# A change to a kernel

A Trainium2 kernel in raw Bass. Each change is traced through the code before it is run; then its result is given, and at the end why.

## The inputs

From the reference program:

~~~python
kernel_name = 'mk_adj_resnorm_d1_adj_r2_491d62'
_drawn_inputs = setup_inputs
def setup_inputs(seed: int=0):
    np.random.seed(seed)
    _w = jnp.asarray
    def _rec_inputs():
        import jax
        import jax.numpy as jnp
        _gk = jax.random.key(seed)
        x = -1.394e-06 + 0.9999 * jax.random.normal(jax.random.fold_in(_gk, 1), (8192, 256), jnp.float32)
        _w = (1.0 + jnp.arange(8192, dtype=jnp.float32)) ** (-0.5)
        _w = _w / _w.mean()
        _pij = jnp.clip(0.000244141 * _w[:, None] * _w[None, :], 0.0, 1.0)
        _a = jax.random.uniform(jax.random.fold_in(_gk, 2), (8192, 8192)) < _pij
        adj = _a.astype(jnp.int32)
        return (x, adj)
    x, adj = _rec_inputs()
    def _L0_gnn_setup():
        import jax, jax.numpy as jnp
        import numpy as np
        N = 4096
        IN_F = 256
        OUT_F = 256
        ALPHA = 0.2
        NEG_BIG = -9000000000000000.0
        key = jax.random.key(seed)
        k1, k2, k3, k4 = jax.random.split(key, 4)
        adjacency = jax.random.randint(k1, (N, N), 0, 2, dtype=jnp.int32)
        features = jax.random.normal(k2, (N, IN_F), dtype=jnp.float32)
        W = jax.random.normal(k3, (IN_F, OUT_F), dtype=jnp.float32) * (1.0 / np.sqrt(IN_F))
        attn = jax.random.normal(k4, (2 * OUT_F, 1), dtype=jnp.float32) * 0.05
        return {'adjacency': adjacency, 'features': features, 'W': W, 'attn': attn}
    _L0_gnn_all = _L0_gnn_setup()
    _L0_gnn_in = {k: v for k, v in _L0_gnn_all.items() if k in ('W', 'attn')}
    del _L0_gnn_all
    return {'x': x, 'adj': adj, 'L0_gnn_W': _L0_gnn_in['W'], 'L0_gnn_attn': _L0_gnn_in['attn']}
def setup_inputs(seed=0):
    import zlib
    import numpy as np
    out = dict(_drawn_inputs(seed))
    spreads = {}
    factors = {}
    for name, (base, spread) in spreads.items():
        noise = np.random.default_rng([zlib.crc32(name.encode()), seed]).standard_normal(out[name].shape)
        drawn = base * np.exp(spread * noise) if base else spread * noise
        out[name] = jnp.asarray(drawn.astype(out[name].dtype))
    for name, factor in factors.items():
        out[name] = (out[name] * factor).astype(out[name].dtype)
    return out
~~~

## The kernel

This version passes the check below. Parts that the changes do not touch are left out, as marked.

~~~python
from contextlib import ExitStack
import math
import numpy as np
import concourse.bass as bass
from concourse import mybir
F32 = mybir.dt.float32
I32 = mybir.dt.int32
U32 = mybir.dt.uint32
BF16 = mybir.dt.bfloat16
ALU = mybir.AluOpType
ACT = mybir.ActivationFunctionType
AX_X = mybir.AxisListType.X
# ... lines 13 to 17 left out
K = 7
ON_PE = 4
BLOCKS = 16
PKS = 2
# ... lines 22 to 28 left out
def gat_resnorm(nc, x, adj, W, attn, out):
    N, D = x.shape
    T = N // P
    C = D // P
    DA = D + 2
    GROUP = 2
    G = T // GROUP
# ... lines 36 to 45 left out
    out_tiles = out.rearrange("(t p) d -> p t d", p=P)
    haug = nc.dram_tensor("haug", (N + 1, DA), F32).ap()
    s2_row = nc.dram_tensor("s2_row", (T, P), F32).ap()
    haug_groups = haug[0:N, :].rearrange("(g u p) d -> p g u d", p=P, u=GROUP)
    with ExitStack() as ctx:
# ... lines 51 to 60 left out
        def sem(name):
            return ctx.enter_context(nc.semaphore(name))
        X = sb("X", [P, T, D], F32)
# ... lines 64 to 66 left out
        GATH = sb("GATH", [P, RING, K * DA], F32)
# ... lines 68 to 70 left out
        diag = sb("diag", [P, 2, 4, P], F32)
        PART = sb("PART", [P, 2, GROUP, D], F32)
        Y = sb("Y", [P, 2, GROUP, D], F32)
# ... lines 74 to 85 left out
        gate = small(8)
# ... lines 87 to 97 left out
        stats = small(6 * GROUP).rearrange("p (u c) -> p u c", u=GROUP)
        mean_var = small(4 * GROUP).rearrange("p (b u c) -> p b u c", b=2, u=GROUP)
        veps = small(GROUP)
        rstd = small(2 * GROUP).rearrange("p (b u) -> p b u", b=2)
        eps = small(GROUP)
        last_degree = small(1)
        minus_half = small(GROUP)
        gath_flat = GATH[:].rearrange("p r f -> p (r f)")
        HBS = 8
        HB = [gath_flat[:, b * GROUP * DA:(b + 1) * GROUP * DA].rearrange("p (u d) -> p u d", u=GROUP)
              for b in range(HBS)]
        at = HBS * GROUP * DA
        XT = [gath_flat[:, at + b * GROUP * D:at + (b + 1) * GROUP * D] for b in range(2)]
        at += 2 * GROUP * D
        x_sum = gath_flat[:, at:at + GROUP * D].rearrange("p (u d) -> p u d", u=GROUP)
        at += GROUP * D
        W_T_flat = gath_flat[:, at:at + C * D]
        W_T = W_T_flat.rearrange("p (o k) -> p o k", o=C)
# ... lines 116 to 120 left out
        y_flat = Y[:].rearrange("p b u d -> p (b u d)")
# ... lines 122 to 127 left out
        TH = T // 2
# ... lines 129 to 142 left out
        probsT = [diag[:, b, :, :].rearrange("p a b -> p (a b)") for b in range(2)]
        d16_flat = D16[:].rearrange("p k q -> p (k q)")
        heavyT = d16_flat[0:T, 0:2 * P].bitcast(F32)
        before = d16_flat[:, 2 * P:4 * P].bitcast(F32)
# ... lines 147 to 176 left out
        MG = 6
# ... lines 178 to 203 left out
        xT_ps = [ps(f"xT_ps{b}", [P, GROUP * D]) for b in range(2)]
        acc = ps("acc", [P, 2, 512])
# ... lines 206 to 209 left out
        proj = [acc, spare]
# ... lines 211 to 239 left out
        scan_steps = sem("scan_steps")
        gathered = [sem(f"gathered{r}") for r in range(RING)]
        pool_gated = sem("pool_gated")
        logit_steps = sem("logit_steps")
        exp_ready = sem("exp_ready")
        weight_steps = sem("weight_steps")
        diag_ready = sem("diag_ready")
        part_steps = sem("part_steps")
        sum_ready = sem("sum_ready")
        agg_ready = sem("agg_ready")
        elu_ready = sem("elu_ready")
        y_steps = sem("y_steps")
# ... lines 252 to 257 stand in the diff
        first_marked = sem("first_marked")
        bits_steps = sem("bits_steps")
        mid_unpacked = sem("mid_unpacked")
        mid_adj_loaded = sem("mid_adj_loaded")
        mid_spread = sem("mid_spread")
        mid_penalty = sem("mid_penalty")
        mid_half_masked = sem("mid_half_masked")
        mid_masked = sem("mid_masked")
        mid_floored = sem("mid_floored")
        mid_max_steps = sem("mid_max_steps")
        mid_sloped = sem("mid_sloped")
        mid_logged = sem("mid_logged")
        mid_exped = sem("mid_exped")
# ... lines 271 to 335 left out
        def pair_step(j):
            return soft_step(GROUP * j + 1)
        LAST = pair_step(G - 1) + 4
        def softs_at(s):
            return [t for t in range(T) if soft_step(t) == s]
        def pairs_at(s):
            return [j for j in range(G) if pair_step(j) == s]
# ... lines 343 to 367 left out
        PARTS = K - ON_PE
# ... lines 369 to 389 left out
        def _(sp):
            def load_x(i):
                sp.dma_start(X[:, X_CUTS[i]:X_CUTS[i + 1], :], x_tiles[:, X_CUTS[i]:X_CUTS[i + 1], :])\
                    .then_inc(x_loaded[i], 16)
            def load_half(q):
                if q >= 4:
                    sp.wait_ge(counted, q - 3)
                half = (q % 2) * HW
                if q == HALVES - 1:
                    sp.dma_start(ADJ[:, q % 4, 0:QW], adj_tiles[:, T - 1, HW:HW + QW]).then_inc(adj_loaded[q % 4], 16)
                    sp.dma_start(ADJ[:, q % 4, QW:], adj_tiles[:, T - 1, HW + QW:]).then_inc(quarter_loaded, 16)
                    return
                sp.dma_start(ADJ[:, q % 4, :], adj_tiles[:, q // 2, half:half + HW]).then_inc(adj_loaded[q % 4], 16)
            def store(j):
                sp.wait_ge(normed, 2 * (j + 1))
                sp.dma_start(out_tiles[:, GROUP * j:GROUP * (j + 1), :], Y[:, j % 2, :, :])\
                    .then_inc(out_stored[j % 2], 16)
            sp.dma_start(Waug[:, :, 0:D], W.rearrange("(c p) d -> p c d", p=P)).then_inc(params_loaded, 16)
            sp.dma_start(a12_flat, attn.rearrange("(c p) one -> p (c one)", p=P),
                         allow_slow_non_contiguous=True).then_inc(params_loaded, 16)
            load_x(0)
            load_half(0)
            load_half(1)
            load_x(1)
            load_half(2)
            load_half(3)
            load_x(2)
            for q in range(4, HALVES):
                load_half(q)
# ... lines 419 to 429 stand in the diff
            pe.wait_ge(params_loaded, 32)
            pe.wait_ge(ident_ready, 1)
            for o in range(C):
                for k in range(C):
                    done = nc.tensor.transpose(xT_ps[0][:, (o * C + k) * P:(o * C + k + 1) * P],
                                               Waug[:, k, o * P:(o + 1) * P], ident[:])
            done.then_inc(wT_ready, 1)
            pe.wait_ge(wT_copied, 1)
            for k in range(C):
                for o in range(C):
                    done = nc.tensor.matmul(acc[:, 0, 2 * k:2 * k + 2], W_T[:, o, k * P:(k + 1) * P],
                                            a12[:, o, :], start=(o == 0), stop=(o == C - 1))
            done.then_inc(wa_ready, 1)
            pe.wait_ge(waug_ready, 2)
            def transposes(g):
                pe.wait_ge(x_loaded[x_chunk(GROUP * g)], 16)
                if g >= 2:
                    pe.wait_ge(xT_copied, g - 1)
                for u in range(GROUP):
                    for c in range(C):
                        at = (u * C + c) * P
                        done = nc.tensor.transpose(xT_ps[g % 2][:, at:at + P],
                                                   X[:, GROUP * g + u, c * P:(c + 1) * P], ident[:])
                done.then_inc(xT_ready, 1)
            def project(g):
# ... lines 455 to 457 left out
                for u in range(GROUP):
                    for c in range(C):
                        at = (u * C + c) * P
                        done = nc.tensor.matmul(proj[g % 2][:, u, 0:DA], XT[g % 2][:, at:at + P], Waug[:, c, :],
                                                start=(c == 0), stop=(c == C - 1))
                done.then_inc(h_ready, 1)
            def pack(q):
# ... lines 465 to 471 left out
                if half == 0 and s >= PKS:
                    pe.wait_ge(scan_steps, SCAN * (s - PKS) + PLACED)
                if q == 2 * PKS:
                    pe.wait_ge(bits_steps, 1)
                for k in range(BH):
                    if q == HALVES - 1 and k == BH // 2:
                        pe.wait_ge(counted, q + 1)
                    done = nc.tensor.matmul(pk[s % PKS][:], D16[:, k, :],
                                            A16[:, q % 2, k * BW:(k + 1) * BW],
                                            start=(half == 0 and k == 0), stop=(half == 1 and k == BH - 1))
                done.then_inc(packed, 1)
            def slots(t):
                j = t // 2
                pe.wait_ge(diag_ready, t + 1)
                if j >= 2:
                    pe.wait_ge(agg_ready, j - 1)
                for k in range(ON_PE):
                    done = nc.tensor.matmul(acc[:, j % 2, (t % 2) * D:(t % 2 + 1) * D], diag[:, t % 2, k, :],
                                            GATH[:, t % RING, k * DA:k * DA + D],
                                            start=(k == 0), stop=(k == ON_PE - 1))
                done.then_inc(sum_ready, 1)
            transposes(0)
            transposes(1)
            for g in range(G):
                project(g)
                if g + 2 < G:
                    transposes(g + 2)
                for q in range(2 * EARLY):
                    if PACK_AFTER[q] == g:
                        pack(q)
            pe.wait_ge(x_summed, G)
            pe.wait_ge(xT_copied, G)
            for c in range(C):
                for u in range(GROUP):
                    done = nc.tensor.matmul(xT_ps[1][:, c:c + 1], x_sum[:, u, c * P:(c + 1) * P], ones,
                                            start=(u == 0), stop=(u == GROUP - 1))
            done.then_inc(mean_x_ready, 1)
            pe.wait_ge(mean_x_copied, 1)
            for c in range(C):
                done = nc.tensor.matmul(xT_ps[1][0:1, 0:D], mean_x[:, c:c + 1], Waug[:, c, 0:D],
                                        start=(c == 0), stop=(c == C - 1))
            done.then_inc(mean_h_ready, 1)
            pe.wait_ge(h_copied, 2 * G)
            nc.tensor.transpose(xT_ps[0][0:T, 0:P], S12[:, :, 1], ident[:]).then_inc(s2_turned, 1)
            def mid_spread_s2(x):
# ... lines 517 to 525 left out
                for t in range(MW // P):
                    row = c * (MW // P) + t
                    done = nc.tensor.matmul(xT_ps[t // 4][:, (t % 4) * P:(t % 4 + 1) * P],
                                            ident[0:T, row:row + 1].broadcast_to([T, P]), s2T,
                                            start=True, stop=True)
                done.then_inc(mid_spread, 1)
            def mid_turn(x):
# ... lines 533 to 537 left out
                for b in range(2):
                    for u in range(4):
                        at = (b * 4 + u) * P
                        done = nc.tensor.transpose(xT_ps[b][:, u * P:(u + 1) * P], mid_probs[:, at:at + P], ident[:])
                    done.then_inc(mid_turned, 1)
            def mid_sums(x):
# ... lines 544 to 548 left out
                for u in range(MW // P):
                    done = nc.tensor.matmul(mid_acc[:], mid_probsT[u // 4][:, (u % 4) * P:(u % 4 + 1) * P],
                                            X[:, c * (MW // P) + u, :], start=(u == 0), stop=(u == MW // P - 1))
                done.then_inc(mid_summed, 1)
            def mid_turn_agg(r):
# ... lines 554 to 556 left out
                for c in range(C):
                    done = nc.tensor.transpose(xT_ps[0][:, c * P:(c + 1) * P], mid_sum[:, c * P:(c + 1) * P], ident[:])
                done.then_inc(mid_agg_turned, 1)
            def mid_project(r):
                pe.wait_ge(mid_agg_copied, r + 1)
                for c in range(C):
                    done = nc.tensor.matmul(mid_acc[:], mid_aggT[:, c * P:(c + 1) * P], Waug[:, c, 0:D],
                                            start=(c == 0), stop=(c == C - 1))
                done.then_inc(mid_h_ready, 1)
# ... lines 566 to 574 left out
            def mid_list(k):
                pe.wait_ge(mid_marked, k + 1)
                for t in range(MG):
                    done = nc.tensor.matmul(list_ps[:, 2 * P:2 * P + 3], mid_marks[:, t, :], mid_ids[:, k * MG + t, :],
                                            start=(k == 0 and t == 0), stop=(k == MT // MG - 1 and t == MG - 1))
                done.then_inc(mid_listed, 1)
# ... lines 581 to 603 left out
            def list_rows(g, half):
                marks = marks_first if known(g) else marks_later
                pe.wait_ge(onehot_ready, 2 * g + half + 1)
                for t in range(TH):
                    done = nc.tensor.matmul(pk[0][:, 0:3], marks[:, t, :], row_ids[:, half * TH + t, :],
                                            start=(half == 0 and t == 0), stop=(half == 1 and t == TH - 1))
                done.then_inc(onehot_used, 1)
# ... lines 611 to 626 left out
            def dense_round(g, more):
                for n in range(NB + 1):
# ... lines 629 to 631 left out
                    if n < NB:
# ... lines 633 to 636 left out
                        for u in range(TB):
                            at = (n * TB + u) * P
                            done = nc.tensor.transpose(xT_ps[n % 2][:, u * P:(u + 1) * P], probs[:, at:at + P],
                                                       ident[:])
                        done.then_inc(probsT_ready, 1)
                    if n >= 1:
# ... lines 643 to 646 left out
                        for u in range(TB):
                            done = nc.tensor.matmul(acc[:, 0, 0:D], probsT[m % 2][:, u * P:(u + 1) * P],
                                                    X[:, m * TB + u, :], start=(m == 0 and u == 0),
                                                    stop=(m == NB - 1 and u == TB - 1))
                        done.then_inc(dense_sum, 1)
                pe.wait_ge(dense_steps, 9 * g + 3)
                for c in range(C):
                    done = nc.tensor.transpose(xT_ps[0][:, c * P:(c + 1) * P], rows_sum[:, c * P:(c + 1) * P],
                                               ident[:])
                done.then_inc(agg_turned, 1)
                pe.wait_ge(dense_steps, 9 * g + 4)
                for c in range(C):
                    done = nc.tensor.matmul(acc[:, 1, 0:D], aggT[:, c * P:(c + 1) * P], Waug[:, c, 0:D],
                                            start=(c == 0), stop=(c == C - 1))
                done.then_inc(h_sum_ready, 1)
            rounds(pe, heavy_rows(pe), rank_rows, dense_round)
        @block.vector
        def _(dve):
# ... lines 665 to 670 left out
            for k in range(BH):
                dve.tensor_scalar(D16[:, k, :], ident[:], 2.0 ** -k, None, ALU.mult).then_inc(d16_ready, 1)
# ... lines 673 to 675 left out
            for k in range(C):
                dve.tensor_copy(Waug[:, k, D:DA], acc[:, 0, 2 * k:2 * k + 2]).then_inc(waug_ready, 1)
# ... lines 678 to 682 left out
            def copy_h(g):
# ... lines 684 to 686 left out
                dve.tensor_copy(S12[:, GROUP * g:GROUP * (g + 1), :], proj[g % 2][:, :, D:DA]).then_inc(h_copied, 1)
                dve.tensor_copy(HB[g % HBS], proj[g % 2][:, :, 0:DA]).then_inc(h_copied, 1)
            def scan_max(s):
# ... lines 690 to 692 left out
                dve.memset(gate[:, 0:1], 0.0)
# ... lines 694 to 696 left out
            def mark_first(q):
# ... lines 698 to 700 left out
                if q == 1:
                    dve.wait_ge(first_marked, 2)
                    dve.tensor_scalar(degree[:, 0, 1:2], degree[:, 0, 1:2], HALF_SCALE, None, ALU.mult)\
                        .then_inc(first_degree, 1)
            def keep_bits():
                dve.tensor_scalar(first_words, pk[0][:], 2.0 ** (BLOCKS - 1), None, ALU.mult).then_inc(bits_steps, 1)
# ... lines 707 to 720 left out
            def scan_places(s):
                dve.wait_ge(scan_steps, SCAN * s + MAXED)
                dve.memset(gate[:, 1:2], 0.0)
                dve.max_index(places, vals[:, 0:FOUND], pk[s % PKS][:]).then_inc(scan_steps, 1)
            def scan_ids(s):
# ... lines 726 to 729 left out
                dve.tensor_tensor(vals[:, FOUND:], vals[:, 0:FOUND], lead.bitcast(F32), ALU.subtract)\
# ... lines 731 to 735 left out
                dve.scalar_tensor_tensor(out=score.rearrange("p (a b) -> p a b", a=2),
                                         in0=expo.rearrange("p (a b) -> p a b", a=2), scalar=float(BW),
                                         in1=places.unsqueeze(1).broadcast_to([P, 2, FOUND]),
                                         op0=ALU.mult, op1=ALU.subtract).then_inc(scan_steps, 1)
                dve.wait_ge(scan_steps, SCAN * s + 6)
                dve.memset(gate[:, 6:7], 0.0)
                dve.max(best, score).then_inc(scan_steps, 1)
                dve.wait_ge(scan_steps, SCAN * s + 7)
                dve.tensor_scalar(score[:, 0:FOUND], best, -1.0, float(BW * ZERO_BITS), ALU.mult, ALU.add)\
# ... lines 745 to 747 left out
                dve.tensor_scalar(pens[:, r, 1:K], best[:, 1:K], NO_EDGE, NEG_BIG, ALU.is_le, ALU.mult)\
# ... lines 749 to 751 left out
            def soft_logits(t):
# ... lines 753 to 759 left out
                dve.scalar_tensor_tensor(out=lz, in0=z, scalar=SLOPE, in1=z, op0=ALU.mult,
# ... lines 761 to 766 left out
            def soft_weights(t):
# ... lines 768 to 771 left out
                dve.tensor_scalar(weight, expd[:, b, :], rden[:, 0:1], None, ALU.mult).then_inc(weight_steps, 1)
                dve.wait_ge(weight_steps, WEIGHTS * t + 2)
                if t >= 2:
                    dve.wait_ge(sum_ready, t - 1)
                dve.tensor_tensor(diag[:, b, 0:ON_PE, :], ident[:].unsqueeze(1).broadcast_to([P, ON_PE, P]),
                                  weight[:, 0:ON_PE].unsqueeze(2).broadcast_to([P, ON_PE, P]), ALU.mult)\
                    .then_inc(diag_ready, 1)
                part = PART[:, j % 2, b, :]
                for k in range(ON_PE, K):
                    rows = GATH[:, r, k * DA:k * DA + D]
                    if k == ON_PE:
                        dve.tensor_scalar(part, rows, weight[:, k:k + 1], None, ALU.mult).then_inc(part_steps, 1)
                    else:
                        dve.wait_ge(part_steps, PARTS * t + k - ON_PE)
                        dve.scalar_tensor_tensor(out=part, in0=rows, scalar=weight[:, k:k + 1], in1=part,
                                                 op0=ALU.mult, op1=ALU.add).then_inc(part_steps, 1)
            def aggregate(j):
                dve.wait_ge(sum_ready, 2 * j + 2)
                dve.wait_ge(part_steps, PARTS * (2 * j + 2))
                dve.tensor_tensor(PART[:, j % 2, :, :], acc[:, j % 2, :].rearrange("p (u d) -> p u d", u=GROUP),
                                  PART[:, j % 2, :, :], ALU.add).then_inc(agg_ready, 1)
            def residual(j):
                b = j % 2
                dve.wait_ge(elu_ready, j + 1)
                dve.scalar_tensor_tensor(out=Y[:, b, :, :], in0=Y[:, b, :, :], scalar=1.0,
                                         in1=X[:, GROUP * j:GROUP * (j + 1), :], op0=ALU.min, op1=ALU.add)\
                    .then_inc(y_steps, 1)
                dve.wait_ge(y_steps, 4 * j + 1)
                dve.scalar_tensor_tensor(out=Y[:, b, :, :], in0=PART[:, b, :, :], scalar=0.0, in1=Y[:, b, :, :],
                                         op0=ALU.max, op1=ALU.add).then_inc(y_steps, 1)
                dve.wait_ge(y_steps, 4 * j + 2)
                for u in range(GROUP):
                    dve.bn_stats(stats[:, u, :], Y[:, b, u, :]).then_inc(y_steps, 1)
                dve.wait_ge(y_steps, 4 * j + 4)
                if j >= 2:
                    dve.wait_ge(rstd_ready, 2 * (j - 1))
                    dve.wait_ge(normed, 2 * (j - 1))
                dve.memset(gate[:, 2:3], 0.0)
                for u in range(GROUP):
                    dve.bn_aggr(mean_var[:, b, u, :], stats[:, u, :]).then_inc(var_ready, 1)
            def normalise(j):
                b = j % 2
                dve.wait_ge(rstd_ready, 2 * (j + 1))
# ... lines 815 to 820 stand in the diff
            for g in range(G):
                copy_h(g)
                if g + 2 < G:
                    copy_xT(g + 2)
                if g in (2, 4):
                    mark_first(g // 2 - 1)
                for s in range(EARLY):
                    if PACK_AFTER[2 * s + 1] == g:
                        pieces += [(scan_max, s), (scan_places, s), (scan_ids, s)]
                if pieces and g + 1 < G:
                    piece, s = pieces.pop(0)
                    piece(s)
            dve.wait_ge(mean_x_ready, 1)
            dve.tensor_scalar(mean_x, xT_ps[1][:, 0:C], 1.0 / N, None, ALU.mult).then_inc(mean_x_copied, 1)
# ... lines 835 to 845 left out
            def mid_mask(x):
# ... lines 847 to 850 left out
                if c == 0:
                    dve.tensor_scalar(mid_s1_slope, s1, SLOPE, None, ALU.mult).then_inc(mid_s1_ready, 1)
                dve.wait_ge(mid_penalty, x + 1)
                dve.wait_ge(mid_spread, x + 1)
                dve.memset(gate[:, 7:8], 0.0)
                for b in range(2):
                    half = mid_logit[:, b * MW // 2:(b + 1) * MW // 2]
                    done = dve.tensor_tensor_reduce(half, xT_ps[b][:], half, 1.0, -3.0e38, ALU.subtract, ALU.max,
                                                    mid_max[:, b:b + 1])
                    done.then_inc(mid_half_masked if b == 0 else mid_masked, 1)
# ... lines 861 to 871 left out
                dve.scalar_tensor_tensor(out=mid_m[:, x % 2:x % 2 + 1], in0=mid_z, scalar=SLOPE, in1=mid_z,
                                         op0=ALU.mult, op1=ALU.max).then_inc(mid_max_steps, 1)
# ... lines 874 to 877 left out
                dve.tensor_scalar(mid_negm, mid_m[:, x % 2:x % 2 + 1], -1.0, None, ALU.mult).then_inc(mid_max_steps, 1)
                before = x % 2 if c == 0 else (x + 1) % 2
                dve.tensor_tensor(mid_drop, mid_m[:, before:before + 1], mid_m[:, x % 2:x % 2 + 1], ALU.subtract)\
# ... lines 881 to 886 left out
            def mid_add(x):
# ... lines 888 to 896 left out
                else:
                    dve.wait_ge(mid_added, x)
                    dve.wait_ge(mid_den_steps, x)
                    dve.scalar_tensor_tensor(out=mid_sum, in0=mid_sum, scalar=mid_scale[:, b:b + 1], in1=mid_acc[:],
                                             op0=ALU.mult, op1=ALU.add).then_inc(mid_added, 1)
                    dve.scalar_tensor_tensor(out=mid_total, in0=mid_total, scalar=mid_scale[:, b:b + 1],
                                             in1=mid_den[:, b:b + 1], op0=ALU.mult, op1=ALU.add)\
                        .then_inc(mid_den_steps, 1)
            def mid_divide(r):
# ... lines 906 to 911 left out
                dve.tensor_scalar(mid_sum, mid_sum, mid_rden, None, ALU.mult).then_inc(mid_agg_steps, 1)
# ... lines 913 to 918 left out
            def mid_residual(r):
                rows = X[:, 0, :] if r == 0 else mid_y
# ... lines 921 to 924 left out
                dve.scalar_tensor_tensor(out=mid_y, in0=mid_sum, scalar=0.0, in1=rows, op0=ALU.max, op1=ALU.add)\
# ... lines 926 to 930 left out
                dve.bn_stats(mid_stats, mid_y).then_inc(mid_y_steps, 1)
                dve.wait_ge(mid_y_steps, 4 * r + 3)
                dve.memset(gate[:, 4:5], 0.0)
                dve.bn_aggr(mid_mv, mid_stats).then_inc(mid_y_steps, 1)
            def mid_normalise(r):
                dve.wait_ge(mid_rstd_steps, 2 * (r + 1))
                dve.tensor_scalar(mid_y, mid_y, mid_mv[:, 0:1], mid_rstd[:, 0:1], ALU.subtract, ALU.mult)\
                    .then_inc(mid_normed, 1)
            def mid_note():
# ... lines 940 to 945 left out
                dve.scalar_tensor_tensor(out=handled[:, here], in0=degree[:, here, 1], scalar=1.0 / HALF_SCALE,
                                         in1=degree[:, here, 0], op0=ALU.mult, op1=ALU.add).then_inc(mid_noted, 1)
# ... lines 948 to 955 left out
            def mid_rank_rows():
                dve.wait_ge(mid_ranked, 1)
                dve.scalar_tensor_tensor(out=mid_rank, in0=list_ps[:, P:P + T], scalar=1.0, in1=handled,
                                         op0=ALU.add, op1=ALU.mult).then_inc(mid_rank_steps, 1)
# ... lines 960 to 962 left out
                dve.scalar_tensor_tensor(out=handled, in0=mid_rank, scalar=P - 0.5, in1=handled, op0=ALU.is_le,
                                         op1=ALU.mult).then_inc(mid_rank_steps, 1)
                dve.wait_ge(mid_rank_steps, 3)
                dve.wait_ge(first_degree, 1)
                dve.scalar_tensor_tensor(out=handled[:, 0:1], in0=degree[:, 0:1, 1], scalar=1.0 / HALF_SCALE,
                                         in1=degree[:, 0:1, 0], op0=ALU.mult, op1=ALU.add).then_inc(mid_rank_steps, 1)
# ... lines 969 to 972 left out
                dve.tensor_scalar(mid_z, handled[:, 0:1], -float(N), float(N), ALU.mult, ALU.add)\
# ... lines 974 to 984 left out
            def mid_finish_list():
# ... lines 986 to 988 left out
                dve.scalar_tensor_tensor(out=list_id[:, 0:1], in0=listed[:, 0:1], scalar=float(P),
                                         in1=listed[:, 1:2], op0=ALU.mult, op1=ALU.add).then_inc(mid_list_steps, 1)
                dve.wait_ge(mid_list_steps, 2)
                dve.scalar_tensor_tensor(out=list_id[:, 1:2], in0=listed[:, 2:3], scalar=-float(N),
                                         in1=list_id[:, 0:1], op0=ALU.mult, op1=ALU.add).then_inc(mid_list_steps, 1)
# ... lines 994 to 996 left out
                dve.tensor_scalar(mid_next[:, 2:3], list_id[:, 1:2], float(DA // 2), float(DA // 2 * (N + 1) - 1),
                                  ALU.mult, ALU.add).then_inc(mid_list_steps, 1)
                for c in range(MC):
                    dve.tensor_scalar(mid_parts[:, c:c + 1], list_id[:, 1:2], float(MC), float(MC * N + c),
                                      ALU.mult, ALU.add).then_inc(mid_list_steps, 1)
# ... lines 1002 to 1031 left out
            def before_scan(s):
                for j in pairs_at(s - 4):
                    normalise(j)
                for t in softs_at(s - 1):
                    soft_weights(t)
            def after_scan(s):
                for t in softs_at(s):
                    soft_logits(t)
                for j in pairs_at(s - 2):
                    residual(j)
                for j in pairs_at(s - 1):
                    aggregate(j)
# ... lines 1044 to 1055 left out
            dve.scalar_tensor_tensor(out=rank, in0=degree[:, :, 1], scalar=1.0 / HALF_SCALE, in1=degree[:, :, 0],
                                     op0=ALU.mult, op1=ALU.add).then_inc(degrees_summed, 1)
# ... lines 1058 to 1060 left out
            dve.tensor_tensor(heavy[:], heavy[:], handled, ALU.subtract).then_inc(heavy_noted, 1)
            dve.wait_ge(heavy_noted, 1)
            dve.tensor_reduce(heavy_in_row, heavy[:], AX_X, ALU.add).then_inc(heavy_noted, 1)
            soft_logits(T - 3)
            mid_copy_agg(1)
            dve.wait_ge(heavy_total, 1)
            dve.tensor_copy(n_heavy[0:1, :], list_ps[0:1, 3 * P:3 * P + 1]).then_inc(heavy_counted, 1)
            residual(G - 3)
            soft_weights(T - 3)
            mid_copy_h(1)
            soft_logits(T - 2)
            soft_weights(T - 2)
            aggregate(G - 2)
            mid_residual(1)
# ... lines 1075 to 1086 stand in the diff
                dve.wait_ge(ranks_ready, 1)
                dve.scalar_tensor_tensor(out=rank, in0=list_ps[:, P:P + T], scalar=1.0, in1=heavy[:], op0=ALU.add,
                                         op1=ALU.mult).then_inc(rank_steps, 1)
                dve.wait_ge(rank_steps, 1)
                dve.tensor_scalar(rank, rank, -1.0, None, ALU.add).then_inc(rank_ready, 1)
            L = 4 + CH
            def mark_ranks(g, half):
                marks = marks_first if known(g) else marks_later
                if half == 0:
                    dve.wait_ge(rank_ready, g + 1)
                    if known(g):
                        dve.wait_ge(dense_consts, 7)
# ... lines 1099 to 1103 left out
            def finish_list(g):
# ... lines 1105 to 1111 left out
                dve.scalar_tensor_tensor(out=list_id[:, 0:1], in0=listed[:, 0:1], scalar=float(P),
                                         in1=listed[:, 1:2], op0=ALU.mult, op1=ALU.add).then_inc(list_steps, 1)
                dve.wait_ge(list_steps, L * g + 2)
                dve.scalar_tensor_tensor(out=list_id[:, 1:2], in0=listed[:, 2:3], scalar=-float(N),
                                         in1=list_id[:, 0:1], op0=ALU.mult, op1=ALU.add).then_inc(list_steps, 1)
                dve.wait_ge(list_steps, L * g + 3)
                dve.tensor_scalar(next_rows, list_id[:, 1:2], float(N), None, ALU.add).then_inc(list_steps, 1)
                for c in range(CH):
                    dve.tensor_scalar(next_parts[:, c:c + 1], list_id[:, 1:2], float(CH), float(CH * N + c),
                                      ALU.mult, ALU.add).then_inc(list_steps, 1)
            def mask_columns(g, chunks):
                for c in chunks:
                    cols = slice(c * CW, (c + 1) * CW)
                    dve.wait_ge(adj_gathered[c], 16 * g + 16)
                    dve.tensor_scalar(logit[:, cols], rows_adj[:, cols], 0.0, NEG_BIG / SLOPE, ALU.is_le, ALU.mult)\
                        .then_inc(pen_ready, 1)
                    dve.wait_ge(pen_ready, CH * g + c + 1)
                    dve.memset(gate[:, 3:4], 0.0)
                    dve.tensor_tensor_reduce(logit[:, cols], logit[:, cols], s2_all[:, cols], 1.0, -3.0e38,
                                             ALU.add, ALU.max, chunk_max[:, c:c + 1]).then_inc(masked_ready, 1)
            def row_maxima(g):
# ... lines 1133 to 1138 left out
                dve.scalar_tensor_tensor(out=lz[:, 0:1], in0=z[:, 0:1], scalar=SLOPE, in1=z[:, 0:1],
                                         op0=ALU.mult, op1=ALU.max).then_inc(dense_max, 1)
                dve.wait_ge(dense_max, 4 * g + 3)
                dve.tensor_scalar(neg_max[:, 0:1], lz[:, 0:1], -1.0, None, ALU.mult).then_inc(dense_max, 1)
            def make_logits(g, chunks):
                for c in chunks:
# ... lines 1145 to 1147 left out
                    dve.tensor_scalar(slope_z, logit[:, cols], rows_h[:, D:D + 1], SLOPE, ALU.add, ALU.mult)\
# ... lines 1149 to 1152 left out
            def dense_round(g, more):
# ... lines 1154 to 1170 left out
                dve.tensor_scalar(rows_sum, acc[:, 0, 0:D], rden[:, 0:1], None, ALU.mult).then_inc(dense_steps, 1)
                dve.wait_ge(dense_steps, 9 * g + 3)
                dve.memset(gate[:, 4:5], 0.0).then_inc(sum_taken, 1)
# ... lines 1174 to 1179 left out
                dve.tensor_copy(rows_sum, acc[:, 1, 0:D]).then_inc(dense_steps, 1)
                dve.wait_ge(dense_steps, 9 * g + 5)
                dve.wait_ge(x_gathered, 16 * g + 16)
                dve.scalar_tensor_tensor(out=rows_y, in0=rows_sum, scalar=0.0, in1=rows_x, op0=ALU.max,
                                         op1=ALU.add).then_inc(dense_steps, 1)
                with more():
                    make_logits(g + 1, [1])
                dve.wait_ge(dense_steps, 9 * g + 6)
                dve.wait_ge(dense_exp, g + 1)
                dve.scalar_tensor_tensor(out=rows_y, in0=rows_e, scalar=1.0, in1=rows_y, op0=ALU.min,
                                         op1=ALU.add).then_inc(dense_steps, 1)
                dve.wait_ge(dense_steps, 9 * g + 7)
                dve.bn_stats(stats[:, 0, :], rows_y).then_inc(dense_steps, 1)
# ... lines 1193 to 1199 stand in the diff
                mark_ranks(0, 0)
                mark_ranks(0, 1)
                finish_list(0)
                dve.wait_ge(s2_loaded, 16)
                mask_columns(0, range(CH))
                row_maxima(0)
                make_logits(0, [0])
                make_logits(0, [1])
            rounds(dve, heavy_rows(dve), first, dense_round)
        @block.scalar
        def _(act):
            def count(q):
# ... lines 1212 to 1224 left out
            def soft_exp(t):
# ... lines 1226 to 1229 left out
                act.activation(expd[:, b, :], logits[:, b, :], ACT.Exp, bias=neg_max[:, b:b + 1],
                               accum_out=den[:, b:b + 1]).then_inc(exp_ready, 1)
            def elu_exp(j):
                b = j % 2
                act.wait_ge(agg_ready, j + 1)
                if j < 2:
                    act.wait_ge(extras_stored, 32)
                    act.wait_ge(mean_h_ready, 1)
                else:
                    act.wait_ge(out_stored[b], 16 * (j // 2))
                act.activation(Y[:, b, :, :], PART[:, b, :, :], ACT.Exp).then_inc(elu_ready, 1)
# ... lines 1241 to 1254 left out
            def mid_exp(x):
# ... lines 1256 to 1263 left out
                act.activation(mid_probs, mid_logit, ACT.Exp, bias=mid_negm, accum_out=mid_den[:, b:b + 1])\
                    .then_inc(mid_exped, 1)
                act.activation(mid_scale[:, b:b + 1], mid_drop, ACT.Exp).then_inc(mid_scaled, 1)
# ... lines 1267 to 1270 left out
            def mid_elu_exp(r):
                act.wait_ge(mid_h_copied, r + 1)
                act.activation(mid_e, mid_sum, ACT.Exp).then_inc(mid_elu, 1)
# ... lines 1274 to 1288 left out
                count(q)
            for s in range(EARLY, T):
                count(2 * s)
                for x in chunk_at(s - 2):
                    mid_penalise(x)
                count(2 * s + 1)
                for t in softs_at(s - 1):
                    soft_exp(t)
                for j in pairs_at(s - 2):
                    elu_exp(j)
                mid_pieces(s)
            soft_exp(T - 3)
            mid_elu_exp(1)
# ... lines 1302 to 1308 stand in the diff
                act.wait_ge(logits_ready, CH * g + c + 1)
                act.activation(probs[:, cols], logit[:, cols], ACT.Exp, bias=neg_max[:, 0:1],
                               accum_out=chunk_den[:, c:c + 1]).then_inc(probs_ready, 1)
            def dense_round(g, more):
                for n in range(NB):
                    act.wait_ge(probsT_ready, NB * g + n + 1)
                    if n >= 2:
                        act.wait_ge(dense_sum, NB * g + n - 1)
                    act.activation(probsT[n % 2], xT_ps[n % 2][:], ACT.Copy).then_inc(probsT_copied, 1)
                    if n in (0, 3, 5):
                        exps(g, (0, 3, 5).index(n) + 1)
                with more():
# ... lines 1321 to 1323 left out
                act.activation(rows_e, rows_sum, ACT.Exp).then_inc(dense_exp, 1)
            rounds(act, heavy_rows(act), lambda: exps(0, 0), dense_round)
        @block.gpsimd
        def _(pool):
# ... lines 1328 to 1332 left out
            pool.memset(minus_half, -0.5).then_inc(consts_ready, 1)
            pool.memset(eps, EPS).then_inc(consts_ready, 1)
# ... lines 1335 to 1351 left out
            def sum_x(g):
                pool.wait_ge(x_loaded[x_chunk(GROUP * g)], 16)
                if g >= 1:
                    pool.wait_ge(x_summed, g)
                pool.tensor_tensor(x_sum, x_sum, X[:, GROUP * g:GROUP * (g + 1), :], ALU.add).then_inc(x_summed, 1)
# ... lines 1357 to 1359 left out
            for g in range(G):
                for m in range(min(3 * g // 2, G), min(3 * (g + 1) // 2, G)):
# ... lines 1362 to 1368 left out
            for b in range(HBS):
                pool.wait_ge(h_stored[b], 16 * (G // HBS))
            pool.wait_ge(extras_stored, 32)
            def gather(t):
                r = t % RING
                pool.wait_ge(scan_steps, SCAN * t + IDS_READY)
                if t >= RING:
                    pool.wait_ge(sum_ready, t - RING + 1)
                    pool.wait_ge(part_steps, PARTS * (t - RING + 1))
                if t >= 1:
                    pool.wait_ge(pool_gated, t)
                pool.tensor_tensor(pool_gate, minus_half[:, 0:1], minus_half[:, 0:1], ALU.add)\
# ... lines 1381 to 1386 left out
            def inverse_std(j):
                b = j % 2
                pool.wait_ge(var_ready, 2 * (j + 1))
                if j >= 1:
                    pool.wait_ge(rstd_ready, 2 * j)
                if j >= 2:
                    pool.wait_ge(normed, 2 * (j - 1))
                pool.tensor_tensor(veps, mean_var[:, b, :, 1], eps, ALU.add).then_inc(rstd_ready, 1)
                pool.wait_ge(rstd_ready, 2 * j + 1)
                pool.tensor_tensor(rstd[:, b, :], veps, minus_half, ALU.pow).then_inc(rstd_ready, 1)
# ... lines 1397 to 1410 left out
            def mid_gate():
# ... lines 1412 to 1414 left out
                pool.tensor_tensor(pool_gates[:, 5:6], minus_half[:, 0:1], minus_half[:, 0:1], ALU.add)\
# ... lines 1416 to 1436 left out
            def mid_inverse_std(r):
# ... lines 1438 to 1440 left out
                pool.tensor_tensor(mid_rstd[:, 1:2], mid_mv[:, 1:2], eps[:, 0:1], ALU.add).then_inc(mid_rstd_steps, 1)
                pool.wait_ge(mid_rstd_steps, 2 * r + 1)
                pool.tensor_tensor(mid_rstd[:, 0:1], mid_rstd[:, 1:2], minus_half[:, 0:1], ALU.pow)\
                    .then_inc(mid_rstd_steps, 1)
            def mid_store(r):
                pool.wait_ge(mid_normed, r + 1)
                if r == 0:
                    pool.wait_ge(out_stored[0], 16)
                else:
                    for b in range(2):
                        pool.wait_ge(out_stored[b], 16 * (MID_TILES // 2 // 2 + 1))
# ... lines 1452 to 1468 left out
            for t in range(T):
                gather(t)
                mid_pieces(t)
                for j in range(G):
                    if std_after(j) == t:
                        inverse_std(j)
            def prepare(g):
                rows = bass.IndirectOffsetOnAxis(ap=next_rows, axis=0)
# ... lines 1477 to 1480 left out
                pool.tensor_tensor(pool_gates[:, at:at + 1], minus_half[:, 0:1], minus_half[:, 0:1], ALU.add)
# ... lines 1482 to 1487 left out
                if known(g):
                    pool.wait_ge(sum_ready, T - 2)
                    pool.wait_ge(part_steps, PARTS * (T - 2))
                pool.indirect_dma_start(out=rows_h, out_offset=None, in_=haug, in_offset=rows,
                                        bounds_check=N - 1, oob_is_err=False).then_inc(rows_gathered, 16)
            def dense_round(g, more):
                rows = bass.IndirectOffsetOnAxis(ap=round_rows, axis=0)
                pool.wait_ge(list_steps, (4 + CH) * (g + 1))
                pool.tensor_tensor(pool_gates[:, 2:3], minus_half[:, 0:1], minus_half[:, 0:1], ALU.add)
                pool.tensor_copy(round_rows, next_rows).then_inc(round_taken, 1)
                pool.wait_ge(round_taken, g + 1)
                pool.tensor_tensor(pool_gates[:, 4:5], minus_half[:, 0:1], minus_half[:, 0:1], ALU.add)
                pool.indirect_dma_start(out=rows_x, out_offset=None, in_=x, in_offset=rows,
# ... lines 1501 to 1504 left out
                pool.tensor_tensor(veps[:, 0:1], mean_var[:, 0, 0, 1:2], eps[:, 0:1], ALU.add).then_inc(dense_norm, 1)
                pool.wait_ge(dense_norm, 4 * g + 1)
                pool.tensor_tensor(rstd[:, 0, 0:1], veps[:, 0:1], minus_half[:, 0:1], ALU.pow).then_inc(dense_norm, 1)
                pool.tensor_tensor(rows_y, rows_y, mean_var[:, 0, 0, 0:1].broadcast_to([P, D]), ALU.subtract)\
                    .then_inc(dense_norm, 1)
                pool.wait_ge(dense_norm, 4 * g + 3)
                pool.tensor_tensor(rows_y, rows_y, rstd[:, 0, 0:1].broadcast_to([P, D]), ALU.mult)\
                    .then_inc(dense_norm, 1)
                pool.wait_ge(dense_norm, 4 * g + 4)
                pool.tensor_tensor(pool_gates[:, 3:4], minus_half[:, 0:1], minus_half[:, 0:1], ALU.add)
                pool.indirect_dma_start(out=out, out_offset=rows, in_=rows_y, in_offset=None,
                                        bounds_check=N - 1, oob_is_err=False).then_inc(rows_stored, 16)
                pool.wait_ge(rows_stored, 16 * g + 16)
                pool.tensor_tensor(veps[:, 0:1], minus_half[:, 0:1], minus_half[:, 0:1], ALU.add)\
                    .then_inc(round_open, 1)
# ... lines 1520 to 1529 stand in the diff
                pool.wait_ge(mid_stored, 32)
                pool.dma_start(s2_all, s2_row.rearrange("t p -> (t p)").partition_broadcast(P)).then_inc(s2_loaded, 16)
                prepare(0)
            rounds(pool, heavy_rows(pool), first, dense_round)
_INS = ['x', 'adj', 'L0_gnn_W', 'L0_gnn_attn']
def kernel(**inputs):
    import concourse.bacc as _bacc
    from concourse import mybir as _mybir
    from concourse.bass_utils import run_bass_kernel_spmd as _run
    nc = _bacc.Bacc("TRN2", target_bir_lowering=False, num_devices=1)
    arrays, args = {}, []
    for name in _INS:
# ... lines 1542 to 1550 left out
~~~

## The check

Each version is built for the chip and then run in the instruction-level simulator with its race detector on. The run must end, and the outputs must be finite and agree with the reference within bounds. A version can fail by a data race, a semaphore race, a deadlock, NaN or inf, wrong values, a read of memory that it has not written, or a refusal by the build. The simulator fills memory that was never written with NaN and refuses most reads of bytes that still belong to an earlier tile.

## Change 1, to the kernel above

~~~diff
--- before.py
+++ after.py
@@ -252,6 +252,11 @@
         var_ready = sem("var_ready")
         rstd_ready = sem("rstd_ready")
         normed = sem("normed")
+        last_agg = sem("last_agg")
+        last_elu = sem("last_elu")
+        last_y = sem("last_y")
+        last_var = sem("last_var")
+        last_rstd = sem("last_rstd")
         out_stored = [sem(f"out_stored{b}") for b in range(2)]
         mid_consts = sem("mid_consts")
         first_degree = sem("first_degree")
@@ -419,11 +424,14 @@
                 for j in range(G):
                     if 2 * (pair_step(j) + 4) + 4 == q:
                         store(j)
-            for j in range(G):
+            for j in range(G - 1):
                 if 2 * (pair_step(j) + 4) + 4 >= HALVES:
                     store(j)
-            for b in range(2):
-                sp.wait_ge(out_stored[b], 16 * (G // 2))
+            for u in range(GROUP):
+                sp.wait_ge(normed, 2 * (G - 1) + u + 1)
+                sp.dma_start(out_tiles[:, T - 2 + u, :], Y[:, 1, u, :]).then_inc(out_stored[1], 16)
+            sp.wait_ge(out_stored[0], 16 * (G // 2))
+            sp.wait_ge(out_stored[1], 16 * (G // 2) + 16)
             sp.wait_ge(mid_stored, 32)
         @block.tensor
         def _(pe):
@@ -815,6 +823,32 @@
                 for u in range(GROUP):
                     dve.tensor_scalar(Y[:, b, u, :], Y[:, b, u, :], mean_var[:, b, u, 0:1], rstd[:, b, u:u + 1],
                                       ALU.subtract, ALU.mult).then_inc(normed, 1)
+            def last_aggregate(u):
+                t = T - 2 + u
+                dve.wait_ge(sum_ready, t + 1)
+                dve.wait_ge(part_steps, PARTS * (t + 1))
+                dve.tensor_tensor(PART[:, 1, u, :], acc[:, 1, u * D:(u + 1) * D], PART[:, 1, u, :], ALU.add)\
+                    .then_inc(last_agg, 1)
+            def last_residual(u):
+                rows = Y[:, 1, u, :]
+                dve.wait_ge(last_elu, u + 1)
+                dve.scalar_tensor_tensor(out=rows, in0=rows, scalar=1.0, in1=X[:, T - 2 + u, :], op0=ALU.min,
+                                         op1=ALU.add).then_inc(last_y, 1)
+                dve.wait_ge(last_y, 3 * u + 1)
+                dve.scalar_tensor_tensor(out=rows, in0=PART[:, 1, u, :], scalar=0.0, in1=rows, op0=ALU.max,
+                                         op1=ALU.add).then_inc(last_y, 1)
+                dve.wait_ge(last_y, 3 * u + 2)
+                dve.wait_ge(var_ready, 2 * (G - 1))
+                dve.bn_stats(stats[:, u, :], rows).then_inc(last_y, 1)
+                dve.wait_ge(last_y, 3 * u + 3)
+                dve.wait_ge(rstd_ready, 2 * (G - 2))
+                dve.wait_ge(normed, 2 * (G - 2))
+                dve.memset(gate[:, 2:3], 0.0)
+                dve.bn_aggr(mean_var[:, 1, u, :], stats[:, u, :]).then_inc(last_var, 1)
+            def last_normalise(u):
+                dve.wait_ge(last_rstd, 2 * (u + 1))
+                dve.tensor_scalar(Y[:, 1, u, :], Y[:, 1, u, :], mean_var[:, 1, u, 0:1], rstd[:, 1, u:u + 1],
+                                  ALU.subtract, ALU.mult).then_inc(normed, 1)
             copy_xT(0)
             copy_xT(1)
             pieces = []
@@ -1075,12 +1109,15 @@
             normalise(G - 3)
             soft_logits(T - 1)
             soft_weights(T - 1)
+            last_aggregate(0)
             residual(G - 2)
-            aggregate(G - 1)
+            last_residual(0)
+            last_aggregate(1)
             mid_normalise(1)
             normalise(G - 2)
-            residual(G - 1)
-            normalise(G - 1)
+            last_residual(1)
+            last_normalise(0)
+            last_normalise(1)
             def rank_rows():
                 dve.wait_ge(turned, 1)
                 dve.tensor_copy(heavyT, list_ps[0:T, 0:P]).then_inc(turned_copied, 1)
@@ -1193,7 +1230,8 @@
                 dve.wait_ge(dense_steps, 9 * g + 8)
                 dve.memset(gate[:, 5:6], 0.0)
                 dve.bn_aggr(mean_var[:, 0, 0, :], stats[:, 0, :]).then_inc(dense_steps, 1)
-            dve.wait_ge(agg_ready, G)
+            dve.wait_ge(agg_ready, G - 1)
+            dve.wait_ge(last_agg, GROUP)
             dve.memset(gate[:, 4:5], 0.0).then_inc(sum_taken, 1)
             def first():
                 rank_rows()
@@ -1302,7 +1340,10 @@
             soft_exp(T - 2)
             elu_exp(G - 2)
             soft_exp(T - 1)
-            elu_exp(G - 1)
+            act.wait_ge(out_stored[1], 16 * (G // 2 - 1))
+            for u in range(GROUP):
+                act.wait_ge(last_agg, u + 1)
+                act.activation(Y[:, 1, u, :], PART[:, 1, u, :], ACT.Exp).then_inc(last_elu, 1)
             def exps(g, c):
                 cols = slice(c * CW, (c + 1) * CW)
                 act.wait_ge(dense_max, 4 * g + 4)
@@ -1520,10 +1561,17 @@
             mid_inverse_std(1)
             inverse_std(G - 2)
             mid_store(1)
-            inverse_std(G - 1)
+            pool.wait_ge(rstd_ready, 2 * (G - 1))
+            pool.wait_ge(normed, 2 * (G - 2))
+            for u in range(GROUP):
+                pool.wait_ge(last_var, u + 1)
+                pool.tensor_tensor(veps[:, u:u + 1], mean_var[:, 1, u, 1:2], eps[:, 0:1], ALU.add).then_inc(last_rstd, 1)
+                pool.wait_ge(last_rstd, 2 * u + 1)
+                pool.tensor_tensor(rstd[:, 1, u:u + 1], veps[:, u:u + 1], minus_half[:, 0:1], ALU.pow)\
+                    .then_inc(last_rstd, 1)
             def first():
-                for b in range(2):
-                    pool.wait_ge(out_stored[b], 16 * (G // 2))
+                pool.wait_ge(out_stored[0], 16 * (G // 2))
+                pool.wait_ge(out_stored[1], 16 * (G // 2) + 16)
                 pool.tensor_tensor(veps[:, 0:1], minus_half[:, 0:1], minus_half[:, 0:1], ALU.add)\
                     .then_inc(round_open, 1)
                 dense_constants()
~~~

### Trace

1. The diff in order:
   - Five semaphores are added: `last_agg`, `last_elu`, `last_y`, `last_var`, `last_rstd`.
   - SP: pair G-1 is stored as two DMAs from `Y[:, 1, u, :]`, both on `out_stored[1]`, with a final target of `16 * (G // 2) + 16`.
   - DVE helpers: `last_aggregate`, `last_residual` and `last_normalise` touch `acc[:, 1]`, `PART[:, 1, u]`, `Y[:, 1, u]`, `stats[:, u]` and `mean_var[:, 1, u]`.
   - DVE tail: the new pieces are placed around `residual(G - 2)` and `normalise(G - 2)`.
   - DVE before the rounds: `agg_ready` G becomes G-1 plus `last_agg` 2.
   - ACT: `elu_exp(G - 1)` becomes two half activations.
   - Pool: `inverse_std(G - 1)` becomes two scalar-column chains, and the `first()` waits change.

2. Constants: N = 8192, T = 64, G = 32, GROUP = 2, D = 256, PARTS = 3. The last pair is j = 31, tiles 62 and 63, buffer b = 1.

3. Stores. Does the `out_stored[1]` count close? Pairs 1, 3, ..., 29 give 15 stores, 240. The two half stores add 32, reaching 272, and `16 * 16 + 16` is 272. `out_stored[0]` gets 16 stores, 256. Both halves can be in flight together, but the changed waits ask for the full total, so partial counts from one cannot stand in for the other. SP waits `normed` 63 and 64; `normalise(30)` ends at 62 and the two `last_normalise` calls give 63 and 64. The shapes are [P, D] on both sides. This closes.

4. ACT. The wait `16 * (G // 2 - 1)` is 240, the value the old `elu_exp(31)` used through `16 * (j // 2)`. It says store(29) has left `Y[:, 1]`. The new stores cannot supply any of that 240, since they need `normed` 63, which lies behind `last_elu`. Each half waits `last_agg` u+1, so `PART[:, 1, u, :]` is complete before it is read. `last_residual(u)` waits `last_elu` u+1 before touching Y. The half activation for u = 1 touches other bytes than the DVE work on u = 0. Nothing is open here.

5. DVE statistics. `stats[:, 0]` was last read by `bn_aggr` of `residual(30)`; `var_ready` 62 covers both of them. `last_y` runs 1, 2, 3 for u = 0 and 4, 5, 6 for u = 1, matching `3 * u + 1..3`. `mean_var[:, 1]` was last read by `inverse_std(29)` and `normalise(29)`: `rstd_ready` 60 and `normed` 60 cover them, and `2 * (G - 2)` is 60. No stale buffer is found.

6. Pool. `rstd_ready` 62 says the pow of `inverse_std(30)` has finished with `veps`. `normed` 60 frees `rstd[:, 1]`. For u = 0, `last_var` 1, then `last_rstd` 1, then 2; for u = 1, `last_var` 2, then 3, then 4. `last_normalise` waits 2 and 4. All operands are SBUF [P, 1], so Pool never touches PSUM. These values agree.

7. Can the tail lock up? DVE order is `soft_weights(63)`, `last_aggregate(0)`, `residual(30)`, `last_residual(0)`, `last_aggregate(1)`, `mid_normalise(1)`, `normalise(30)`, `last_residual(1)`, and the two normalises. `last_residual(0)` needs ACT's first half, which needs only `last_agg` 1 and store(29), whose `normed` 60 comes before. Pool's `mid_store(1)` needs `mid_normed` 2 and earlier stores, and DVE reaches `mid_normalise(1)` without Pool's last chain. PE's `slots(63)` needs `diag_ready` 64 and `agg_ready` 30. No cycle appears in printed lines. Hidden waits on the full old counts, for instance in the omitted dense-round lines, are not shown, and no verdict rests on them.

8. PSUM. `acc = ps("acc", [P, 2, 512])` in fp32 makes each `acc[:, b, :]` 512 × 4 = 2048 bytes. Tile 62 writes columns 0..255 of `acc[:, 1]` and tile 63 writes columns 256..511, by `(t % 2) * D:(t % 2 + 1) * D`. The Trainium skill's PSUM page gives a bank as 2 KiB per partition, so both tiles sit in one bank, on all four quadrants. Dense outputs at `acc[:, 0, 0:D]` and `acc[:, 1, 0:D]` fit the same layout.

9. Is DVE's read of tile 62 ordered against PE's writes of tile 63? `last_aggregate(0)` waits `sum_ready` t+1 = 63 and `part_steps` 189. `sum_ready` 63 is posted by the last matmul of `slots(62)`. `slots(63)` posts 64, which `last_aggregate(0)` does not ask for. The former `aggregate(31)` waited `2 * j + 2` = 64 and so had both tiles behind it.

10. Could PE instead be held until that read ends? `slots(63)` has two printed waits: `diag_ready` 64 and `agg_ready` j-1 = 30. `diag_ready` 64 comes from the `diag` multiply inside `soft_weights(63)`, which DVE runs before `last_aggregate(0)`. `agg_ready` 30 is far in the past. `last_agg` is waited by ACT and later by DVE, never by a printed PE line. No order exists in either direction.

11. Do they really meet in time? After `diag_ready` 64, DVE has three PART operations of 256 elements with waits between, then `last_aggregate(0)`. At (N+151)/0.96 for fp32, three take about 1.3 µs. PE is released by the same increment and runs four fp32 matmuls of 256 columns into the bank. The Trainium skill does not give an fp32 matmul time, so a certain overlap in time is not established; an unordered pair is.

12. Does disjointness of columns close it? The bytes read (0..255) and written (256..511) are disjoint, and `start=True` clears only flags, so tile 62's data stays. The Trainium skill's PSUM page, however, states that TensorE writing and VectorE reading one bank × quadrant raise `PSUM_COLLISION` even at disjoint columns, and asks for guarding by bank × quadrant. A same-bank order would close this, and step 10 found none.

13. `last_aggregate(1)` waits `sum_ready` 64, with no later slot, so it is clean. The later `sum_taken` sits behind `last_agg` 2 and protects the dense rounds' use of `acc`.

14. Weighing: values, semaphore totals and buffer reuse all agree. The one fault is the VectorE read of `acc[:, 1, 0:256]` beside TensorE writes of `acc[:, 1, 256:512]`, unordered on every schedule. The forecast is a reported PSUM bank conflict. What remains for a pass is a detector judging by bytes alone or by the actual timing.

Verdict before the run: it fails with a data race (chance of passing: 17 in 100).

### Result

The version failed with a data race.

~~~text
PsumBankConflict: PSUM bank conflict (core 0): DVE READ(acc) and the earlier PE WRITE(acc) both use PSUM bank 3, partitions 0-31, and nothing orders them: the earlier instruction is PE instruction #1971 and engine DVE is only synchronized with PE instructions through #1967.
Prior Instruction I-2947 :  PE Matmult out=[dt.float32@acc_set+768:[[1024, 128], [1, 256]]] in=[dt.float32@GATH_set+6192:[[7224, 128], [1, 256]], dt.float32@diag_set+896:[[1024, 128], [1, 128]]] start_tensor_calc=False stop_tensor_calc=True tile_size=(128, 128) tile_position=(0, 0)  update:S[sum_ready]++1
Current Instruction I-7621 : DVE TensorTensor wait:S[part_steps]>=189 out=[dt.float32@PART_set+512:[[1024, 128], [1, 256]]] in=[dt.float32@acc_set+512:[[1024, 128], [1, 256]], dt.float32@PART_set+512:[[1024, 128], [1, 256]]] op=AluOpType.add  update:S[last_agg]++1
~~~

## Trying a fix

Steps 8 to 12 found it: DVE's `acc_set+512` read in `last_aggregate(0)` is synchronized through PE #1967, the end of `slots(62)`; #1971, the end of `slots(63)`, writes `acc_set+768` in bank 3. Another bank for tile 63, free after `agg_ready` 31, keeps the early half; `sum_ready` 64 would delay it.

~~~diff
--- before.py
+++ after.py
@@ -493,7 +493,8 @@
                 pe.wait_ge(diag_ready, t + 1)
                 if j >= 2:
-                    pe.wait_ge(agg_ready, j - 1)
+                    pe.wait_ge(agg_ready, j if t == T - 1 else j - 1)
+                bank = 0 if t == T - 1 else j % 2
                 for k in range(ON_PE):
-                    done = nc.tensor.matmul(acc[:, j % 2, (t % 2) * D:(t % 2 + 1) * D], diag[:, t % 2, k, :],
+                    done = nc.tensor.matmul(acc[:, bank, (t % 2) * D:(t % 2 + 1) * D], diag[:, t % 2, k, :],
                                             GATH[:, t % RING, k * DA:k * DA + D],
                                             start=(k == 0), stop=(k == ON_PE - 1))
@@ -828,5 +829,5 @@
                 dve.wait_ge(sum_ready, t + 1)
                 dve.wait_ge(part_steps, PARTS * (t + 1))
-                dve.tensor_tensor(PART[:, 1, u, :], acc[:, 1, u * D:(u + 1) * D], PART[:, 1, u, :], ALU.add)\
+                dve.tensor_tensor(PART[:, 1, u, :], acc[:, 1 - u, u * D:(u + 1) * D], PART[:, 1, u, :], ALU.add)\
                     .then_inc(last_agg, 1)
             def last_residual(u):
~~~

Tile 63 now writes `acc[:, 0, D:2 * D]`, so the early read of `acc[:, 1, 0:D]` has its bank to itself. `agg_ready` 31 orders the write after `aggregate(30)`, which DVE runs before `soft_weights(63)`, so no cycle arises. `sum_taken` still follows both reads and should guard the dense rounds. The remaining risk is an omitted line that waits on an old count or relies on the old pair order; the printed counts make a pass likely. Chance of passing: 86 in 100.

The patched version passed the check.

The pass confirms that separate banks remove the conflict and that the wait for `agg_ready` 31 causes no deadlock; the patched version was not run on a chip. The patch cures the fault and keeps the early read free to overlap `slots(63)`. The added wait asks for little more, since DVE issues `aggregate(30)` before the multiply in `soft_weights(63)` that posts `diag_ready` 64. Waiting for `sum_ready` 64 in `last_aggregate(0)` is another place to mend, at the cost of that overlap. No hunk was tested alone.

## Why change 1 failed

The message decides it: DVE's read and PE's write use one PSUM bank on the same partitions with nothing ordering them, and such a pair needs an order even at disjoint columns. Before the change, `aggregate(31)` waited for `sum_ready` 64, so it read only after both tiles were written.

On a chip, overlap in time would raise `PSUM_COLLISION` and can corrupt the read, by the skill page. Whether the two overlap is not run.

The trace in hindsight. The forecast of a data race was right. Steps 9, 10 and 12 decided it, and they hold. Step 7 leaves open the waits in left-out lines, and step 11 leaves the overlap in time open. The result settles the doubt in step 14: the checker judges this pair, two engines in one PSUM bank, by bank and order, not by bytes or by the actual timing. The patched version also settles, for the simulator, that the change's other new counts do not deadlock.

To carry over. When a drain of a multi-tile PSUM bank is split so that one tile is read early, check whether the matmuls of the remaining tile write the same bank and quadrant with nothing ordering them against that read, even at disjoint columns.
